# Half-precision edge continuation mask (DRAM scratch, staging and SBUF ring), with the integer iota's scratch space moved

A Trainium2 kernel in raw Bass, reviewed for correctness before it was run.

## The reference

~~~python
import numpy as np
import jax
import jax.numpy as jnp
def _softmax(x, axis=-1):
    return jax.nn.softmax(x, axis=axis)
def _gelu(x):
    return jax.nn.gelu(x, approximate=True)
def _silu(x):
    return jax.nn.silu(x)
def _sigmoid(x):
    return jax.nn.sigmoid(x)
def _layernorm(x, axis=-1, eps=1e-05):
    m = jnp.mean(x, axis=axis, keepdims=True)
    v = jnp.var(x, axis=axis, keepdims=True)
    return (x - m) / jnp.sqrt(v + eps)
def _scatter_add(tgt, idx, src, axis=0):
    return tgt.at[idx].add(src)
def _segment_sum(src, seg, n):
    return jax.ops.segment_sum(src, seg, n)
kernel_name = 'mk_gnn_preln_d4_gnn_r64_479575'
def setup_inputs(seed: int=0):
    np.random.seed(seed)
    _w = jnp.asarray
    def _rec_inputs():
        import jax
        import jax.numpy as jnp
        _gk = jax.random.key(seed)
        x = -0.0001006 + 1 * jax.random.normal(jax.random.fold_in(_gk, 1), (100000, 96), jnp.float32)
        src = jax.random.randint(jax.random.fold_in(_gk, 2), (50000,), 0, 100000, jnp.int32)
        dst = jnp.minimum((100000 * jax.random.uniform(jax.random.fold_in(_gk, 3), (50000,)) ** 2.0).astype(jnp.int32), 99999)
        _o = jnp.argsort(dst, stable=True)
        src = src[_o]
        dst = dst[_o]
        edge_attr_32 = 0.000196303 + 1.00016 * jax.random.normal(jax.random.fold_in(_gk, 12), (50000, 32), jnp.float32)
        edge_attr_96 = jax.random.uniform(jax.random.fold_in(_gk, 13), (50000, 96), jnp.float32, 0.0, 1.11111)
        return (x, src, dst, edge_attr_32, edge_attr_96)
    x, src, dst, edge_attr_32, edge_attr_96 = _rec_inputs()
    def _L0_gnn_setup():
        import jax, jax.numpy as jnp
        import numpy as np
        N, E = (50000, 12500)
        ND, ED = (96, 32)
        def _gelu(x):
            return jax.nn.gelu(x, approximate=False)
        key = jax.random.key(seed)
        ks = jax.random.split(key, 16)
        s = lambda fan_in: 1.0 / np.sqrt(fan_in)
        inp = {'x': jax.random.normal(ks[0], (N, ND), jnp.float32), 'edge_index': jax.random.randint(ks[1], (2, E), 0, N, jnp.int32), 'edge_attr': jax.random.normal(ks[2], (E, ED), jnp.float32), 'mW1': jax.random.uniform(ks[3], (ND + ED, ND), jnp.float32, -s(ND + ED), s(ND + ED)), 'mb1': jnp.zeros((ND,), jnp.float32), 'mW2': jax.random.uniform(ks[4], (ND, ND), jnp.float32, -s(ND), s(ND)), 'mb2': jnp.zeros((ND,), jnp.float32), 'gW1': jax.random.uniform(ks[5], (ND + ED, ND), jnp.float32, -s(ND + ED), s(ND + ED)), 'gb1': jnp.zeros((ND,), jnp.float32), 'gW2': jax.random.uniform(ks[6], (ND, 1), jnp.float32, -s(ND), s(ND)), 'gb2': jnp.zeros((1,), jnp.float32), 'uW1': jax.random.uniform(ks[7], (2 * ND, ND), jnp.float32, -s(2 * ND), s(2 * ND)), 'ub1': jnp.zeros((ND,), jnp.float32), 'uW2': jax.random.uniform(ks[8], (ND, ND), jnp.float32, -s(ND), s(ND)), 'ub2': jnp.zeros((ND,), jnp.float32), 'ln_g': jnp.ones((ND,), jnp.float32), 'ln_b': jnp.zeros((ND,), jnp.float32)}
        return inp
    _L0_gnn_all = _L0_gnn_setup()
    _L0_gnn_in = {k: v for k, v in _L0_gnn_all.items() if k in ('mW1', 'mb1', 'mW2', 'mb2', 'gW1', 'gb1', 'gW2', 'gb2', 'uW1', 'ub1', 'uW2', 'ub2', 'ln_g', 'ln_b')}
    del _L0_gnn_all
    def _L1_gnn_setup():
        import jax, jax.numpy as jnp
        import numpy as np
        N_NODES = 50000
        N_EDGES = 12500
        D = 96
        EDGE_DROP = 0.1
        key = jax.random.key(seed)
        ks = jax.random.split(key, 12)
        d2 = 2 * D
        s1 = 1.0 / np.sqrt(d2)
        s2 = 1.0 / np.sqrt(D)
        h = jax.random.normal(ks[0], (N_NODES, D), dtype=jnp.float32)
        src = jax.random.randint(ks[1], (N_EDGES,), 0, N_NODES, dtype=jnp.int32)
        dst = jax.random.randint(ks[2], (N_EDGES,), 0, N_NODES, dtype=jnp.int32)
        Wm1 = jax.random.uniform(ks[3], (d2, D), jnp.float32, -s1, s1)
        bm1 = jnp.zeros((D,), jnp.float32)
        Wm2 = jax.random.uniform(ks[4], (D, D), jnp.float32, -s2, s2)
        bm2 = jnp.zeros((D,), jnp.float32)
        Wu1 = jax.random.uniform(ks[5], (d2, D), jnp.float32, -s1, s1)
        bu1 = jnp.zeros((D,), jnp.float32)
        Wu2 = jax.random.uniform(ks[6], (D, D), jnp.float32, -s2, s2)
        bu2 = jnp.zeros((D,), jnp.float32)
        keep = 1.0 - EDGE_DROP
        drop_mask = (jax.random.uniform(ks[7], (N_EDGES, D)) < keep).astype(jnp.float32) / keep
        return {'h': h, 'Wm1': Wm1, 'bm1': bm1, 'Wm2': Wm2, 'bm2': bm2, 'Wu1': Wu1, 'bu1': bu1, 'Wu2': Wu2, 'bu2': bu2, 'drop_mask': drop_mask, 'src': src, 'dst': dst}
    _L1_gnn_all = _L1_gnn_setup()
    _L1_gnn_in = {k: v for k, v in _L1_gnn_all.items() if k in ('Wm1', 'bm1', 'Wm2', 'bm2', 'Wu1', 'bu1', 'Wu2', 'bu2')}
    del _L1_gnn_all
    def _L2_gnn_setup():
        import jax, jax.numpy as jnp
        import numpy as np
        N_NODES = 50000
        N_EDGES = 12500
        D_IN = 96
        D_OUT = 96
        key = jax.random.key(seed)
        k1, k2, k3, k4 = jax.random.split(key, 4)
        x = jax.random.normal(k1, (N_NODES, D_IN), dtype=jnp.float32)
        edge_index = jax.random.randint(k2, (2, N_EDGES), 0, N_NODES, dtype=jnp.int64)
        W = jax.random.normal(k3, (D_IN, D_OUT), dtype=jnp.float32) * (1.0 / np.sqrt(D_IN))
        b = jax.random.normal(k4, (D_OUT,), dtype=jnp.float32) * 0.01
        return {'x': x, 'edge_index': edge_index, 'W': W, 'b': b}
    _L2_gnn_all = _L2_gnn_setup()
    _L2_gnn_in = {k: v for k, v in _L2_gnn_all.items() if k in ('W', 'b')}
    del _L2_gnn_all
    def _L3_gnn_setup():
        import jax, jax.numpy as jnp
        import numpy as np
        N_NODES = 50000
        N_EDGES = 12500
        D = 96
        N_LAYERS = 3
        def _gnn_forward(h, src, dst, weights, biases):
            N = h.shape[0]
            ones = jnp.ones(src.shape[0], dtype=h.dtype)
            out_deg = jnp.clip(jax.ops.segment_sum(ones, src, num_segments=N), 1.0)
            in_deg = jnp.clip(jax.ops.segment_sum(ones, dst, num_segments=N), 1.0)
            norm_src = (out_deg ** (-0.5))[:, None]
            norm_dst = (in_deg ** (-0.5))[:, None]
            for W, b in zip(weights, biases):
                x = h * norm_src
                m = jax.ops.segment_sum(x[src], dst, num_segments=N)
                m = m * norm_dst
                h = jax.nn.relu(m @ W + b)
            return h
        key = jax.random.key(seed)
        ks = jax.random.split(key, 3 + 2 * N_LAYERS)
        h = jax.random.normal(ks[0], (N_NODES, D), dtype=jnp.float32)
        src = jax.random.randint(ks[1], (N_EDGES,), 0, N_NODES, dtype=jnp.int64)
        dst = jax.random.randint(ks[2], (N_EDGES,), 0, N_NODES, dtype=jnp.int64)
        inp = {'h': h, 'src': src, 'dst': dst}
        scale = 1.0 / np.sqrt(D)
        for i in range(N_LAYERS):
            inp[f'W{i}'] = jax.random.normal(ks[3 + 2 * i], (D, D), dtype=jnp.float32) * scale
            inp[f'b{i}'] = jnp.zeros((D,), dtype=jnp.float32)
        return inp
    _L3_gnn_all = _L3_gnn_setup()
    _L3_gnn_in = {k: v for k, v in _L3_gnn_all.items() if k in ('W0', 'b0', 'W1', 'b1', 'W2', 'b2')}
    del _L3_gnn_all
    return {'x': x, 'src': src, 'dst': dst, 'edge_attr_32': edge_attr_32, 'edge_attr_96': edge_attr_96, 'L0_gnn_mW1': _L0_gnn_in['mW1'], 'L0_gnn_mb1': _L0_gnn_in['mb1'], 'L0_gnn_mW2': _L0_gnn_in['mW2'], 'L0_gnn_mb2': _L0_gnn_in['mb2'], 'L0_gnn_gW1': _L0_gnn_in['gW1'], 'L0_gnn_gb1': _L0_gnn_in['gb1'], 'L0_gnn_gW2': _L0_gnn_in['gW2'], 'L0_gnn_gb2': _L0_gnn_in['gb2'], 'L0_gnn_uW1': _L0_gnn_in['uW1'], 'L0_gnn_ub1': _L0_gnn_in['ub1'], 'L0_gnn_uW2': _L0_gnn_in['uW2'], 'L0_gnn_ub2': _L0_gnn_in['ub2'], 'L0_gnn_ln_g': _L0_gnn_in['ln_g'], 'L0_gnn_ln_b': _L0_gnn_in['ln_b'], 'L1_gnn_Wm1': _L1_gnn_in['Wm1'], 'L1_gnn_bm1': _L1_gnn_in['bm1'], 'L1_gnn_Wm2': _L1_gnn_in['Wm2'], 'L1_gnn_bm2': _L1_gnn_in['bm2'], 'L1_gnn_Wu1': _L1_gnn_in['Wu1'], 'L1_gnn_bu1': _L1_gnn_in['bu1'], 'L1_gnn_Wu2': _L1_gnn_in['Wu2'], 'L1_gnn_bu2': _L1_gnn_in['bu2'], 'L2_gnn_W': _L2_gnn_in['W'], 'L2_gnn_b': _L2_gnn_in['b'], 'L3_gnn_W0': _L3_gnn_in['W0'], 'L3_gnn_b0': _L3_gnn_in['b0'], 'L3_gnn_W1': _L3_gnn_in['W1'], 'L3_gnn_b1': _L3_gnn_in['b1'], 'L3_gnn_W2': _L3_gnn_in['W2'], 'L3_gnn_b2': _L3_gnn_in['b2']}
def reference(x, src, dst, edge_attr_32, edge_attr_96, L0_gnn_mW1, L0_gnn_mb1, L0_gnn_mW2, L0_gnn_mb2, L0_gnn_gW1, L0_gnn_gb1, L0_gnn_gW2, L0_gnn_gb2, L0_gnn_uW1, L0_gnn_ub1, L0_gnn_uW2, L0_gnn_ub2, L0_gnn_ln_g, L0_gnn_ln_b, L1_gnn_Wm1, L1_gnn_bm1, L1_gnn_Wm2, L1_gnn_bm2, L1_gnn_Wu1, L1_gnn_bu1, L1_gnn_Wu2, L1_gnn_bu2, L2_gnn_W, L2_gnn_b, L3_gnn_W0, L3_gnn_b0, L3_gnn_W1, L3_gnn_b1, L3_gnn_W2, L3_gnn_b2):
    import jax
    import jax.numpy as jnp
    def _L0_gnn_ref(x, edge_index, edge_attr, mW1, mb1, mW2, mb2, gW1, gb1, gW2, gb2, uW1, ub1, uW2, ub2, ln_g, ln_b):
        import jax, jax.numpy as jnp
        import numpy as np
        N, E = (50000, 12500)
        ND, ED = (96, 32)
        def _gelu(x):
            return jax.nn.gelu(x, approximate=False)
        src, dst = (edge_index[0], edge_index[1])
        edge_input = jnp.concatenate([x[src], edge_attr], axis=-1)
        messages = _gelu(edge_input @ mW1 + mb1) @ mW2 + mb2
        gates = jax.nn.sigmoid(_gelu(edge_input @ gW1 + gb1) @ gW2 + gb2)
        aggregated = jax.ops.segment_sum(messages * gates, dst, num_segments=x.shape[0])
        combined = jnp.concatenate([x, aggregated], axis=-1)
        update = _gelu(combined @ uW1 + ub1) @ uW2 + ub2
        h = x + update
        mu = jnp.mean(h, axis=-1, keepdims=True)
        var = jnp.mean(jnp.square(h - mu), axis=-1, keepdims=True)
        return (h - mu) * jax.lax.rsqrt(var + 1e-05) * ln_g + ln_b
    def _L1_gnn_ref(h, Wm1, bm1, Wm2, bm2, Wu1, bu1, Wu2, bu2, drop_mask, src, dst):
        import jax, jax.numpy as jnp
        import numpy as np
        N_NODES = 50000
        N_EDGES = 12500
        D = 96
        EDGE_DROP = 0.1
        n = h.shape[0]
        e = jnp.concatenate([h[src], h[dst]], axis=-1)
        e = jax.nn.relu(e @ Wm1 + bm1) @ Wm2 + bm2
        e = e * drop_mask
        m = jax.ops.segment_sum(e, dst, num_segments=n)
        z = jnp.concatenate([h, m], axis=-1)
        h_new = jax.nn.relu(z @ Wu1 + bu1) @ Wu2 + bu2
        return h_new
    def _L2_gnn_ref(x, edge_index, W, b):
        import jax, jax.numpy as jnp
        import numpy as np
        N_NODES = 50000
        N_EDGES = 12500
        D_IN = 96
        D_OUT = 96
        num_nodes = x.shape[0]
        src, dst = (edge_index[0], edge_index[1])
        messages = x[src] @ W + b
        out = jax.ops.segment_sum(messages, dst, num_segments=num_nodes)
        deg = jax.ops.segment_sum(jnp.ones((dst.shape[0],), dtype=x.dtype), dst, num_segments=num_nodes)
        deg = jnp.clip(deg, 1.0, None)
        return out / deg[:, None]
    def _L3_gnn_ref(h, src, dst, W0, b0, W1, b1, W2, b2):
        import jax, jax.numpy as jnp
        import numpy as np
        N_NODES = 50000
        N_EDGES = 12500
        D = 96
        N_LAYERS = 3
        def _gnn_forward(h, src, dst, weights, biases):
            N = h.shape[0]
            ones = jnp.ones(src.shape[0], dtype=h.dtype)
            out_deg = jnp.clip(jax.ops.segment_sum(ones, src, num_segments=N), 1.0)
            in_deg = jnp.clip(jax.ops.segment_sum(ones, dst, num_segments=N), 1.0)
            norm_src = (out_deg ** (-0.5))[:, None]
            norm_dst = (in_deg ** (-0.5))[:, None]
            for W, b in zip(weights, biases):
                x = h * norm_src
                m = jax.ops.segment_sum(x[src], dst, num_segments=N)
                m = m * norm_dst
                h = jax.nn.relu(m @ W + b)
            return h
        return _gnn_forward(h, src, dst, (W0, W1, W2), (b0, b1, b2))
    edge_index = jnp.stack([src, dst])
    h = jnp.maximum(_layernorm(x, axis=-1), 0.0)
    x = x + _L0_gnn_ref(h, edge_index, edge_attr_32, L0_gnn_mW1, L0_gnn_mb1, L0_gnn_mW2, L0_gnn_mb2, L0_gnn_gW1, L0_gnn_gb1, L0_gnn_gW2, L0_gnn_gb2, L0_gnn_uW1, L0_gnn_ub1, L0_gnn_uW2, L0_gnn_ub2, L0_gnn_ln_g, L0_gnn_ln_b)
    h = jnp.maximum(_layernorm(x, axis=-1), 0.0)
    x = x + _L1_gnn_ref(h, L1_gnn_Wm1, L1_gnn_bm1, L1_gnn_Wm2, L1_gnn_bm2, L1_gnn_Wu1, L1_gnn_bu1, L1_gnn_Wu2, L1_gnn_bu2, edge_attr_96, src, dst)
    h = jnp.maximum(_layernorm(x, axis=-1), 0.0)
    x = x + _L2_gnn_ref(h, edge_index, L2_gnn_W, L2_gnn_b)
    h = jnp.maximum(_layernorm(x, axis=-1), 0.0)
    x = x + _L3_gnn_ref(h, src, dst, L3_gnn_W0, L3_gnn_b0, L3_gnn_W1, L3_gnn_b1, L3_gnn_W2, L3_gnn_b2)
    return x
_drawn_inputs = setup_inputs
def setup_inputs(seed=0):
    import zlib
    import numpy as np
    out = dict(_drawn_inputs(seed))
    spreads = {'L0_gnn_mb1': (0.0, 2.0),
     'L0_gnn_mb2': (0.0, 2.0),
     'L0_gnn_gb1': (0.0, 0.8),
     'L0_gnn_ub1': (0.0, 0.268),
     'L0_gnn_ub2': (0.0, 0.1),
     'L0_gnn_ln_g': (1.0, 0.2),
     'L0_gnn_ln_b': (0.0, 0.1),
     'L1_gnn_bm1': (0.0, 0.8),
     'L1_gnn_bm2': (0.0, 0.8),
     'L1_gnn_bu1': (0.0, 1.215),
     'L1_gnn_bu2': (0.0, 0.499),
     'L3_gnn_b0': (0.0, 0.8),
     'L3_gnn_b1': (0.0, 0.794),
     'L3_gnn_b2': (0.0, 0.8)}
    factors = {'edge_attr_32': 8.0,
     'edge_attr_96': 8.0,
     'L0_gnn_mW1': 8.0,
     'L0_gnn_mW2': 6.809,
     'L0_gnn_gW1': 8.0,
     'L0_gnn_gW2': 8.0,
     'L1_gnn_Wm1': 7.422,
     'L1_gnn_Wm2': 5.83,
     'L2_gnn_b': 64.0,
     'L3_gnn_W0': 4.653,
     'L3_gnn_W1': 3.896,
     'L3_gnn_W2': 2.676}
    for name, (base, spread) in spreads.items():
        noise = np.random.default_rng([zlib.crc32(name.encode()), seed]).standard_normal(out[name].shape)
        drawn = base * np.exp(spread * noise) if base else spread * noise
        out[name] = jnp.asarray(drawn.astype(out[name].dtype))
    for name, factor in factors.items():
        out[name] = (out[name] * factor).astype(out[name].dtype)
    return out
~~~

## The kernel before

This version passed the check below.

Parts that the change does not touch are left out, as marked.

~~~python
from contextlib import ExitStack
import concourse.bass as bass
from concourse import mybir
F32 = mybir.dt.float32
F16 = mybir.dt.float16
I32 = mybir.dt.int32
ALU = mybir.AluOpType
ACT = mybir.ActivationFunctionType
P = 128
D = 96
DA = 32
N = 100000
E = 50000
G = 4
GE = G * P
EG = 98
ET = EG * G
E_PAD = EG * GE
NG = (N + GE - 1) // GE
UNROLL = 6
GI = 2
GT = 3
HI, LO = 98, 1024
LB = EG
FAR = float(1 << 20)
EPS = 1e-5
GUESS = float(0x5F1FFFF9)
NEWTON = 2.38924456
SCALE = 0.703952253
CUBE = (-3 / 8 * SCALE ** 5, 10 / 8 * SCALE ** 3, -15 / 8 * SCALE)
ROOT = 11
NO_NODE, NO_EDGE = -1, -2
assert HI * LO >= N and E_PAD >= E
class Count:
    def __init__(self, sem, base=0):
        self.sem, self.base = sem, base
def need(eng, count, value):
    sem, base = (count.sem, count.base) if isinstance(count, Count) else (count, 0)
    if not isinstance(value, int) or value > 0:
        eng.wait_ge(sem, value + base)
class Group:
    def __init__(self, turn, c):
        self.turn, self.c = turn, c
        self.j = c if turn is None else turn * UNROLL + c
    def shift(self, by):
        return Group(self.turn, self.c + by)
    def at(self, slots):
        return self.c % slots
    def use(self, slots):
        return self.c // slots if self.turn is None else self.turn * (UNROLL // slots) + self.c // slots
def landed(g, slots, dmas=1):
    return 16 * dmas * (g.use(slots) + 1)
def freed(g, slots, dmas=1):
    return 16 * dmas * g.use(slots)
def ended(n, slots, s, dmas=1):
    return 16 * dmas * ((n - s + slots - 1) // slots)
def half(g):
    return g.c // GT % 2
def pipelined(eng, n, stages):
    most = max(stage[1] for stage in stages)
    last = max([n + most] + [stage[2] for stage in stages if len(stage) > 2])
    first = (most + 2 * UNROLL - 1) // UNROLL * UNROLL
    turns = (n - 1 - first) // UNROLL
    def step(g):
        for stage, lag, *always in stages:
            if g.turn is not None or (always and g.c < always[0]) or (not always and 0 <= g.c - lag < n):
                stage(g.shift(-lag))
    for i in range(first):
        step(Group(None, i))
    with eng.Fori(0, turns) as turn:
        for c in range(UNROLL):
            step(Group(turn, first + c))
    for i in range(first + turns * UNROLL, last):
        step(Group(None, i))
def build(nc, a, out):
    with ExitStack() as ctx:
        def sb(name, shape, dt=F32):
            return ctx.enter_context(nc.sbuf_tensor(name, shape, dt))
        def sem(name):
            return ctx.enter_context(nc.semaphore(name))
        def dram(name, shape, dt=F32):
            return nc.dram_tensor(name, shape, dt, kind="Internal").ap()
        srcp = dram("srcp", (E_PAD,), I32)
        dstp = dram("dstp", (E_PAD + 2,), I32)
        goes_d = dram("goes_d", (E_PAD,))
        info_d = dram("info_d", (HI * LO, 2))
        t1 = dram("t1", (E_PAD + N, D))
        t2 = dram("t2", (E_PAD + N + E_PAD, D))
        c1 = dram("c1", (E_PAD + 1, D))
        c2 = dram("c2", (E_PAD + 1, D))
        ident = sb("ident", [P, P])
        before = sb("before", [HI, HI])
        iota_lo = sb("iota_lo", [P, LO], F16)
        iota_hi_i = sb("iota_hi_i", [P, P], I32)
        iota_hi = sb("iota_hi", [P, P], F16)
        home_i = sb("home_i", [HI, LO], I32)
        mw1 = sb("mw1", [D + DA, D])
        gw1 = sb("gw1", [D + DA, D])
        mw2 = sb("mw2", [D + 1, D])
        gw2 = sb("gw2", [D + 1, 1])
        gw2_wide = sb("gw2_wide", [D + 1, D])
        uw1 = sb("uw1", [D, 2, D])
        uw2 = sb("uw2", [D + 1, D])
        wm1 = sb("wm1", [D, 2, D])
        wm2 = sb("wm2", [D + 1, D])
        wu1 = sb("wu1", [D, 2, D])
        wu2 = sb("wu2", [D + 1, D])
        w2 = sb("w2", [D + 1, D + 1])
        w3 = sb("w3", [D, 3, D])
        bias = sb("bias", [D, 5])
        rows = sb("rows", [P, 5, D])
        relu_b2 = sb("relu_b2", [P, D])
        st_s = sb("st_s", [P, ET], I32)
        st_d = sb("st_d", [P, ET], I32)
        st_p = sb("st_p", [P, ET], I32)
        st_goes = sb("st_goes", [P, ET])
        edge_pad = sb("edge_pad", [1, 2], I32)
        blk_i = sb("blk_i", [LB, 3, 4, P], I32)
        cols = sb("cols", [P, 3, ET])
        out_at = sb("out_at", [P, ET])
        is_last = sb("is_last", [P, ET])
        in_tab = sb("in_tab", [P, ET])
        lo_of = sb("lo_of", [P, 2, ET])
        hi_of = sb("hi_of", [P, 2, ET])
        lo_i = sb("lo_i", [P, 2, ET], I32)
        hi_i = sb("hi_i", [P, 2, ET], I32)
        at = sb("at", [P, 7, ET], I32)
        found = sb("found", [P, 2, ET, 2])
        norms_of = sb("norms_of", [P, 2, ET])
        hot_hi = sb("hot_hi", [P, 2, 2, P], F16)
        apart = sb("apart", [P, 2, 2, P])
        deg = sb("deg", [P, ET])
        off = sb("off", [HI, 1])
        idx = sb("idx", [P, 2, 2, GT * G], I32)
        idx_out = sb("idx_out", [P, 2, GT * G], I32)
        got = sb("got", [P, 2, 2, GT * GI, 2])
        now = sb("now", [P, 2, 2, GT * G])
        xs = sb("xs", [P, 6, G, D])
        xd = sb("xd", [P, 6, G, D])
        hot_lo = xd[:].rearrange("p s c d -> p (s c d)")[:, 0:2 * LO].bitcast(F16)\
            .rearrange("p (s w n) -> p s w n", s=2, w=2)
        hs = sb("hs", [P, 3, G, P])
        hd = sb("hd", [P, 6, G, D])
        mv = sb("mv", [P, 3, 3, G, 3])
        var = sb("var", [P, 3 * G])
        guess = sb("guess", [P, 3 * G])
        sq = sb("sq", [P, 2, 3 * G])
        res = sb("res", [P, 2, 3 * G])
        root1 = sb("root1", [P, 3 * G])
        rstd = sb("rstd", [P, 3, 3, G])
        nmr = sb("nmr", [P, 3, 3, G])
        scaled = sb("scaled", [P, 2, 2, GT * G])
        mv_c = sb("mv_c", [P, 2, GT * G, 3])
        rstd_c = sb("rstd_c", [P, 2, GT * G])
        nmr_c = sb("nmr_c", [P, 2, GT * G])
        hsT = sb("hsT", [P, 2, GE])
        hdT = sb("hdT", [P, 6, GE])
        info = hdT[0:HI, 0:4, :].rearrange("p s e -> p (s e)").rearrange("p (l c) -> p l c", c=2)
        m1 = sb("m1", [D + 1, 2, GE])
        g1 = sb("g1", [D + 1, 2, GE])
        u1 = sb("u1", [D + 1, 2, GE])
        v1 = g1
        per_deg = sb("per_deg", [P, 2, G])
        msg = sb("msg", [P, 2, G, D + 1])
        goes = sb("goes", [P, 3, GE])
        iota_lo_i = goes[:, 0:2, :].rearrange("p s e -> p (s e)").bitcast(I32)
        tanh_g = sb("tanh_g", [D, 2, GE])
        msgT = sb("msgT", [D, 2, GE])
        drop = sb("drop", [P, 3, G, D])
        aggT = sb("aggT", [D + 1, 3, GE])
        y = sb("y", [P, 2, G, D])
        yg = sb("yg", [P, 2, G, D])
        yx = sb("yx", [P, G, D])
        xn = sb("xn", [P, 6, G, D])
        blk = xs[0:LB, 0:4, :, :].rearrange("p s c d -> p (s c d)").rearrange("p (k b e) -> p k b e", k=3, b=4)
        xo = sb("xo", [P, 3, G, D])
        oo = sb("oo", [P, 3, G, D])
        degi, cum = (xn[0:HI, :, :, :].rearrange("p s c d -> p (s c d)")[:, i * LO:(i + 1) * LO] for i in range(2))
        has, home = (b[0:HI, :, :, :].rearrange("p s c d -> p (s c d)")[:, 0:LO] for b in (xo, oo))
        dego = hd[0:HI, :, :, :].rearrange("p s c d -> p (s c d)")[:, 0:LO]
        bank = [ctx.enter_context(nc.psum_tensor(f"bank{i}", [P, 512], F32)) for i in range(8)]
        def tok(b, w=D):
            return b[:, 0:G * w].rearrange("p (a c) -> p a c", c=w)
        weights_in = sem("weights_in")
        consts = sem("consts")
        const_step = sem("const_step")
        pad_set = sem("pad_set")
        staged = sem("staged")
        scratch_out = sem("scratch_out")
        blocks_in = sem("blocks_in")
        blk_f = sem("blk_f")
        blk_t = sem("blk_t")
        col_step = sem("col_step")
        hot = sem("hot")
        hot_his = sem("hot_his")
        counted = sem("counted")
        table_step = sem("table_step")
        offs = sem("offs")
        info_out = sem("info_out")
        pool_turn = sem("pool_turn")
        sp_turn = sem("sp_turn")
        nd_made = sem("nd_made")
        ns_made = sem("ns_made")
        dve_turn = sem("dve_turn")
        rows_ready = sem("rows_ready")
        prev_in = sem("prev_in")
        goes_made = sem("goes_made")
        goes_out = sem("goes_out")
        idx_step = sem("idx_step")
        rows_found = sem("rows_found")
        n_weights = [0]
        signals, passed = {}, {}
        def so_far(name):
            if name not in signals:
                signals[name], passed[name] = sem(name), 0
            return Count(signals[name], passed[name])
        def Phase(n, counts, slots):
            made = {}
            for name, per in counts.items():
                made[name] = so_far(name)
                passed[name] = made[name].base + n * per
            for name, (many, dmas, each) in slots.items():
                made[name] = []
                for k in range(many):
                    made[name].append(so_far(f"{name}{k}"))
                    passed[f"{name}{k}"] += ended((n + each - 1) // each, many, k, dmas)
            return made
        def more(name, k, by):
            passed[f"{name}{k}"] += by
        dn = Phase(NG, dict(norm=1, mx=1, my=1, mz=1, t1=1, r1=1, z1=1, g1=1, u1=1, yx=1, xr=1, x1=1, t2=1, r2=1, z2=1,
                            g2=1, u2=1, fin=1, oo=1, norm2=1, norm_y=1),
                   dict(x_in=(6, 1, 1), x1_out=(6, 1, 1), x2_out=(3, 1, 1), o_out=(3, 1, 1), idx_in=(2, 1, GT),
                        got=(2, 2 * GI * GT, GT), kept=(2, 1, GT)))
        dn["root"] = Count(sem("root_dn"))
        gathered = dict(idx_in=(2, 1, GT), xs=(6, G, 1), goes=(3, 1, 1), x_out=(3, 1, 1))
        edge_slots = dict(gathered, xd=(6, G, 1), attr=(3, 1, 1))
        e0 = Phase(EG, dict(mx=1, norm_s=1, norm=1, tr_s=1, tr=1, evac_s=1, evac=1, hid_g=1, hid=1, act_g=1, act=1,
                            tok_g=1, tok=1, gate=1, msg=1, agg=1, z=1, g=1, u=1, y=1, my=1, norm_y=1, yx=1, xb=1, xr=1),
                   edge_slots)
        more("attr", (EG - 1) % 3, 16)
        e0["root"] = Count(sem("root_e0"))
        e1 = Phase(EG, dict(mx=1, norm_s=1, norm=1, tr_s=1, tr=1, evac_s=1, evac=1, hid=1, act=1, tok=1, msg=1, seg=1,
                            agg=1, z=1, g=1, u=1, xr=1), dict(edge_slots, res=(6, 1, 1)))
        more("attr", (EG - 1) % 3, 16)
        e1["root"] = Count(sem("root_e1"))
        conv = []
        for k in range(4):
            slots = dict(gathered)
            if k in (0, 3):
                slots["res"] = (6, 1, 1)
            if k > 0:
                slots["now_in"] = (2, 1, GT)
            if k == 3:
                slots.pop("x_out")
                slots["out_in"] = (2, 1, GT)
                slots["scattered"] = (3, G, 1)
            counts = dict(h=1, seg=1, agg=1, u=1, xr=1)
            if k < 2:
                counts["mx"] = 1
            if k in (0, 3):
                counts["y"] = 1
            conv.append(Phase(EG, counts, slots))
            if k < 2:
                conv[k]["root"] = Count(sem(f"root_c{k}"))
            if k == 1:
                conv[k]["scaled"] = Count(sem("scaled"))
        def node_start(j):
            return min(j * GE, N - GE) if isinstance(j, int) else j * GE
        def is_last_group(g, n):
            return g.turn is None and g.c == n - 1
        def node_view(t, first):
            return t[bass.ds(first, GE), :].rearrange("(p c) d -> p c d", c=G)
        def edge_view(t, first):
            return t[bass.ds(first, GE), :].rearrange("(c p) d -> p c d", p=P)
        attr_dmas_last = 2
        def attr_landed(g):
            both = 16 * (attr_dmas_last - 1) if g.turn is None and g.c == EG - 1 else 0
            return landed(g, 3) + both
        block = ctx.enter_context(nc.Block())
        @block.sync
        def _(sp):
            def load(dst, src):
                sp.dma_start(dst, src).then_inc(weights_in, 16)
                n_weights[0] += 1
            sp.wait_ge(pad_set, 3)
            whole = E // ET
            for st, name in ((st_s, "src"), (st_d, "dst")):
                sp.dma_start(st[0:whole, :], a[name][0:whole * ET].rearrange("(p t) -> p t", t=ET)).then_inc(staged, 16)
                sp.dma_start(st[whole:whole + 1, 0:E - whole * ET],
                             a[name][whole * ET:E].rearrange("(p t) -> p t", p=1)).then_inc(staged, 16)
            sp.wait_ge(staged, 64)
            sp.dma_start(srcp.rearrange("(p t) -> p t", t=ET), st_s[:]).then_inc(scratch_out, 16)
            sp.dma_start(dstp[1:1 + E_PAD].rearrange("(p t) -> p t", t=ET), st_d[:]).then_inc(scratch_out, 16)
            sp.dma_start(dstp[0:1].rearrange("(p t) -> p t", p=1), edge_pad[:, 0:1]).then_inc(scratch_out, 16)
            sp.dma_start(dstp[E_PAD + 1:E_PAD + 2].rearrange("(p t) -> p t", p=1), edge_pad[:, 1:2]).then_inc(scratch_out, 16)
            sp.wait_ge(scratch_out, 64)
            sp.dma_start(st_p[:], dstp[0:E_PAD].rearrange("(p t) -> p t", t=ET)).then_inc(prev_in, 16)
            for k, flat in enumerate((srcp, dstp[1:1 + E_PAD], dstp[2:2 + E_PAD])):
                sp.dma_start(blk_i[:, k, :, :], flat.rearrange("(b t p) -> t b p", t=LB, p=P)).then_inc(blocks_in, 16)
            load(mw1[:], a["L0_gnn_mW1"][:, :])
            load(gw1[:], a["L0_gnn_gW1"][:, :])
            for w, name, b in ((mw2, "L0_gnn_mW2", "L0_gnn_mb2"), (gw2, "L0_gnn_gW2", "L0_gnn_gb2"),
                               (uw2, "L0_gnn_uW2", "L0_gnn_ub2"), (wm2, "L1_gnn_Wm2", "L1_gnn_bm2"),
                               (wu2, "L1_gnn_Wu2", "L1_gnn_bu2")):
                load(w[0:D, :], a[name][:, :])
                load(w[D:D + 1, :], a[b].rearrange("(p c) -> p c", p=1))
            for w, name in ((uw1, "L0_gnn_uW1"), (wm1, "L1_gnn_Wm1"), (wu1, "L1_gnn_Wu1")):
                load(w[:], a[name].rearrange("(h p) c -> p h c", p=D))
            sp.wait_ge(const_step, 1)
            load(w2[0:D, 0:D], a["L2_gnn_W"][:, :])
            load(w2[D:D + 1, 0:D], a["L2_gnn_b"].rearrange("(p c) -> p c", p=1))
            for k in range(3):
                load(w3[:, k, :], a[f"L3_gnn_W{k}"][:, :])
            for k, name in enumerate(("L0_gnn_mb1", "L0_gnn_gb1", "L0_gnn_ub1", "L1_gnn_bm1", "L1_gnn_bu1")):
                load(bias[:, k:k + 1], a[name].rearrange("(p c) -> p c", c=1))
            for k, name in enumerate(("L0_gnn_ln_g", "L0_gnn_ln_b", "L3_gnn_b0", "L3_gnn_b1", "L3_gnn_b2")):
                load(rows[:, k, :], a[name].partition_broadcast(P))
            sp.wait_ge(weights_in, 16 * n_weights[0])
            for c, k in ((c1, 2), (c2, 3)):
                sp.dma_start(c[E_PAD:E_PAD + 1, :], rows[0:1, k, :]).then_inc(rows_ready, 16)
            sp.wait_ge(goes_made, 1)
            sp.dma_start(goes_d.rearrange("(p t) -> p t", t=ET), st_goes[:]).then_inc(goes_out, 16)
            sp.wait_ge(table_step, 7)
            sp.wait_ge(ns_made, 10)
            sp.dma_start(info_d.rearrange("(h l) c -> h (l c)", l=LO), info[:].rearrange("h l c -> h (l c)"))\
                .then_inc(info_out, 16)
            def idx_columns(ph, g, n, per, planes):
                k = per * (GT if g.turn is not None else min(GT, n - g.j))
                sp.dma_start(idx[:, half(g), 0:planes.stop - planes.start, 0:k], at[:, planes, bass.ds(g.j * per, k)])\
                    .then_inc(ph["idx_in"][half(g)].sem, 16)
            def info_idx(g):
                if g.c % GT == 0:
                    need(sp, dn["got"][half(g)], freed(g, 6, 2 * GI * GT))
                    sp.sem_inc(sp_turn, 1)
                    idx_columns(dn, g, NG, GI, slice(0, 2))
            def info_keep(g):
                last = is_last_group(g, NG)
                if g.c % GT == GT - 1 or last:
                    n = g.c % GT + 1
                    need(sp, dn["got"][half(g)], freed(g, 6, 2 * GI * GT) + 16 * 2 * GI * n)
                    sp.sem_inc(sp_turn, 1)
                    sp.dma_start(found[:, :, bass.ds((g.j - n + 1) * GI, n * GI), :].rearrange("p w e c -> p w (e c)"),
                                 got[:, half(g), :, 0:n * GI, :].rearrange("p w e c -> p w (e c)"))\
                        .then_inc(dn["kept"][half(g)].sem, 16)
            def dense_load(g):
                need(sp, dn["xr"], g.j - 5)
                sp.sem_inc(sp_turn, 1)
                sp.dma_start(xd[:, g.at(6), :, :], node_view(a["x"], node_start(g.j))).then_inc(dn["x_in"][g.at(6)].sem, 16)
            def dense_store_x1(g):
                need(sp, dn["x1"], g.j + 1)
                if is_last_group(g, NG):
                    before = g.shift(-1)
                    need(sp, dn["x1_out"][before.at(6)], landed(before, 6))
                sp.sem_inc(sp_turn, 1)
                sp.dma_start(node_view(t1, node_start(g.j) + E_PAD), xn[:, g.at(6), :, :])\
                    .then_inc(dn["x1_out"][g.at(6)].sem, 16)
            def dense_store_x2(g):
                need(sp, dn["oo"], g.j + 1)
                if is_last_group(g, NG):
                    before = g.shift(-1)
                    need(sp, dn["x2_out"][before.at(3)], landed(before, 3))
                    need(sp, dn["o_out"][before.at(3)], landed(before, 3))
                sp.sem_inc(sp_turn, 1)
                sp.dma_start(node_view(t2, node_start(g.j) + E_PAD), xo[:, g.at(3), :, :])\
                    .then_inc(dn["x2_out"][g.at(3)].sem, 16)
                sp.dma_start(node_view(out, node_start(g.j)), oo[:, g.at(3), :, :]).then_inc(dn["o_out"][g.at(3)].sem, 16)
            pipelined(sp, NG, [(info_idx, 0), (dense_load, 1), (info_keep, 6), (dense_store_x1, 8), (dense_store_x2, 11)])
            def gather_idx(ph, planes):
                def load(g):
                    if g.c % GT == 0:
                        for i in range(GT):
                            was = g.shift(i)
                            need(sp, ph["xs"][was.at(6)], freed(was, 6, G))
                            sp.sem_inc(sp_turn, 1)
                            if "xd" in ph:
                                need(sp, ph["xd"][was.at(6)], freed(was, 6, G))
                                sp.sem_inc(sp_turn, 1)
                        idx_columns(ph, g, EG, G, planes)
                return load
            def edge_phase(ph, t, planes, done):
                attr = a["edge_attr_32"] if ph is e0 else a["edge_attr_96"]
                into = hs[:, :, :, D:D + DA] if ph is e0 else drop[:, :, :, :]
                def edge_load(g):
# ... lines 384 to 390 left out
                    sp.sem_inc(sp_turn, 1)
                    first = g.j * GE
                    if is_last_group(g, EG):
                        full = (E - first) // P
# ... lines 395 to 402 left out
                def goes_load(g):
                    need(sp, ph["agg"], g.j - 2)
                    sp.sem_inc(sp_turn, 1)
                    sp.dma_start(goes[0:D, g.at(3), :], goes_d[bass.ds(g.j * GE, GE)].partition_broadcast(D))\
                        .then_inc(ph["goes"][g.at(3)].sem, 16)
                def edge_store(g):
                    need(sp, ph["xr"], g.j + 1)
                    sp.sem_inc(sp_turn, 1)
                    sp.dma_start(edge_view(t, g.j * GE), xo[:, g.at(3), :, :]).then_inc(ph["x_out"][g.at(3)].sem, 16)
                pipelined(sp, EG, [(gather_idx(ph, planes), 0), (edge_load, 3), (goes_load, 5), (edge_store, done)])
            sp.wait_ge(goes_out, 16)
# ... lines 414 to 418 left out
            for k, ph in enumerate(conv):
# ... lines 420 to 423 left out
                def conv_load(g):
                    need(sp, ph["agg"], g.j - 2)
                    sp.sem_inc(sp_turn, 1)
                    if k in (0, 3):
                        need(sp, ph["xr"], g.j - 5)
                        sp.sem_inc(sp_turn, 1)
                    sp.dma_start(goes[:, g.at(3), :], goes_d[bass.ds(g.j * GE, GE)].partition_broadcast(P))\
                        .then_inc(ph["goes"][g.at(3)].sem, 16)
                    if k in (0, 3):
                        first = g.j * GE + (E_PAD + N if k == 3 else 0)
                        sp.dma_start(xd[:, g.at(6), :, :], edge_view(t2, first)).then_inc(ph["res"][g.at(6)].sem, 16)
                def now_load(g):
# ... lines 436 to 453 left out
                def conv_store(g):
                    need(sp, ph["xr"], g.j + 1)
                    sp.sem_inc(sp_turn, 1)
                    t, first = ((t2, E_PAD + N), (c1, 0), (c2, 0))[k]
                    sp.dma_start(edge_view(t, g.j * GE + first), xo[:, g.at(3), :, :])\
                        .then_inc(ph["x_out"][g.at(3)].sem, 16)
                plane = (2, 4, 5, 5)[k]
# ... lines 461 to 476 left out
        def _(pool):
# ... lines 478 to 482 left out
            nc.gpsimd.affine_select(out=before[:], in_=before[:], compare_op=ALU.is_ge, fill=1.0, base=0,
                                    pattern=[[-1, HI]], channel_multiplier=1).then_inc(consts, 1)
            nc.gpsimd.iota(iota_lo_i[:], pattern=[[1, LO]], base=0, channel_multiplier=0).then_inc(consts, 1)
            nc.gpsimd.iota(iota_hi_i[:], pattern=[[1, P]], base=0, channel_multiplier=0).then_inc(consts, 1)
            nc.gpsimd.iota(home_i[:], pattern=[[1, LO]], base=E_PAD, channel_multiplier=LO).then_inc(consts, 1)
            def gather(into, table, indices, done):
                nc.gpsimd.indirect_dma_start(
# ... lines 490 to 527 left out
            for k, ph in enumerate(conv):
# ... lines 529 to 539 left out
                if k == 1:
                    pool.wait_ge(rows_ready, 32)
                t = (t2[0:E_PAD + N, :], t2, c1, c2)[k]
                def conv_gather(g):
                    col = g.c % GT * G
# ... lines 545 to 691 left out
        def _(pe):
# ... lines 693 to 712 left out
            pe.wait_ge(table_step, 2)
            nc.tensor.matmul(bank[5][0:HI, 0:1], before[:], cum[:, LO - 1:LO], start=True, stop=True)\
                .then_inc(offs, 1)
            def products(into, w, x, done):
# ... lines 717 to 846 left out
        def _(dve):
# ... lines 848 to 863 left out
            dve.wait_ge(consts, 7)
            nc.vector.tensor_copy(iota_lo[:], iota_lo_i[:])
            nc.vector.tensor_copy(iota_hi[:], iota_hi_i[:])
            nc.vector.tensor_copy(home[:], home_i[:])
# ... lines 868 to 873 left out
            dve.wait_ge(prev_in, 16)
            nc.vector.tensor_tensor(st_goes[:], st_d[:], st_p[:], ALU.is_equal).then_inc(goes_made, 1)
            dve.wait_ge(goes_made, 1)
            nc.vector.tensor_copy(st_s[:], cols[:, 0, :])
# ... lines 878 to 882 left out
            for which, st in enumerate((st_s, st_d)):
                nc.vector.tensor_single_scalar(lo_i[:, which, :], st[:], LO - 1, ALU.bitwise_and)
                nc.vector.tensor_single_scalar(hi_i[:, which, :], st[:], LO.bit_length() - 1, ALU.arith_shift_right)
            nc.vector.tensor_tensor(is_last[:], is_last[:], in_tab[:], ALU.mult).then_inc(col_step, 1)
            dve.wait_ge(col_step, 5)
# ... lines 888 to 919 left out
            def degree_roots(into, of, scratch, done):
                p, q, r, t = scratch
                v = nc.vector
                def then(ins, step):
                    ins.then_inc(done, 1)
                    dve.wait_ge(done, step)
                then(v.tensor_single_scalar(p.bitcast(I32), of.bitcast(I32), 1, ALU.arith_shift_right), 1)
                then(v.tensor_scalar(q.bitcast(I32), p.bitcast(I32), -1.0, GUESS, ALU.mult, ALU.add), 2)
                then(v.tensor_tensor(p, q, q, ALU.mult), 3)
                then(v.tensor_tensor(r, p, of, ALU.mult), 4)
# ... lines 930 to 936 left out
            degree_roots(info[:, :, 1], dego,
                         [b[0:HI, i * LO:(i + 1) * LO] for b in x_flat[0:2] for i in range(2)], ns_made)
            dve.wait_ge(weights_in, 16 * n_weights[0])
            nc.vector.tensor_scalar(uw1[:, 1, :], uw1[:, 1, :], 0.5, None, ALU.mult)
# ... lines 941 to 947 left out
            def roots(stats, slots, readers, count, before):
# ... lines 949 to 953 left out
                need(dve, count, before + 1)
                v.tensor_scalar(guess_.bitcast(I32), var_.bitcast(I32), -0.5, GUESS, ALU.mult, ALU.add).then_inc(count.sem, 1)
                need(dve, count, before + 2)
                v.tensor_tensor(sq_[0], guess_, guess_, ALU.mult).then_inc(count.sem, 1)
# ... lines 958 to 1028 left out
            def finish_o(g):
                need(dve, dn["o_out"][g.at(3)], freed(g, 3))
                dve.sem_inc(dve_turn, 1)
                need(dve, dn["fin"], g.j + 1)
                nc.vector.tensor_tensor(oo[:, g.at(3), :, :], xo[:, g.at(3), :, :], wide(relu_b2[:]), ALU.add)\
                    .then_inc(dn["oo"].sem, 1)
            def dense_state(g):
                return upto(g, NG, (dn["norm"], g.j - 2), (dn["norm_y"], g.j - 4), (dn["norm2"], g.j - 6),
# ... lines 1037 to 1047 left out
            need(dve, dn["norm2"], NG)
            nc.vector.tensor_scalar(in_tab[:], found[:, 0, :, 0], float(E_PAD), float(E_PAD + N), ALU.is_lt, ALU.mult)\
                .then_inc(rows_found, 1)
            nc.vector.tensor_copy(norms_of[:, 0, :], found[:, 0, :, 1])
            for which in range(2):
                nc.vector.tensor_copy(at[:, 2 + which, :], found[:, which, :, 0])
            nc.vector.tensor_scalar(at[:, 5, :], found[:, 0, :, 0], float(E_PAD), None, ALU.min)
            dve.wait_ge(rows_found, 1)
            nc.vector.tensor_tensor(at[:, 4, :], found[:, 0, :, 0], in_tab[:], ALU.add).then_inc(rows_found, 1)
            def sums_of(ph, source, made, m, done):
                def sums(g):
                    s, before = g.at(3), (g.at(3) + 2) % 3
                    need(dve, made, g.j + 1)
                    need(dve, ph["goes"][s], landed(g, 3))
                    need(dve, done, g.j - 2)
                    dve.sem_inc(dve_turn, 1)
                    need(dve, ph["agg"], g.j)
                    nc.vector.tensor_tensor_scan(aggT[0:m, s, :], goes[0:m, s, :], source(g),
                                                 aggT[0:m, before, GE - 1:GE], ALU.mult, ALU.add)\
                        .then_inc(ph["agg"].sem, 1)
                return sums
            for ph in (e0, e1):
# ... lines 1070 to 1124 left out
                if not first:
                    for s in range(3):
                        need(dve, e0["x_out"][s], ended(EG, 3, s))
                    nc.vector.memset(aggT[:, 2, GE - 1:GE], 0.0).then_inc(idx_step, 1)
                    dve.wait_ge(idx_step, 2)
                of_round = roots_of(ph, edge_state)
# ... lines 1131 to 1140 left out
            for k, ph in enumerate(conv):
                m = D + 1 if k == 0 else D
                before_ph = e1 if k == 0 else conv[k - 1]
                for s in range(3):
                    need(dve, before_ph["x_out"][s], ended(EG, 3, s))
                nc.vector.memset(aggT[:, 2, GE - 1:GE], 0.0).then_inc(idx_step, 1)
                dve.wait_ge(idx_step, 3 + k)
                def row_moments(g):
# ... lines 1149 to 1210 left out
_INS = ['x', 'src', 'dst', 'edge_attr_32', 'edge_attr_96',
# ... lines 1212 to 1216 left out
_OUTS = [((100000, 96), 'float32')]
def kernel(**inputs):
# ... lines 1219 to 1224 left out
    for name in _INS:
        arr = _np.ascontiguousarray(inputs[name])
        arrays[f"in_{name}_dram"] = arr
        aps[name] = nc.dram_tensor(f"in_{name}_dram", arr.shape, _mybir.dt.from_np(arr.dtype), kind="ExternalInput").ap()
    out = nc.dram_tensor("out_0_dram", _OUTS[0][0], _mybir.dt.float32, kind="ExternalOutput").ap()
# ... lines 1230 to 1233 left out
~~~

## The change

The 0/1 mask that tells the segmented scan whether an edge continues the previous edge's destination is kept in fp16 instead of fp32, in `st_goes`, `goes_d` and the three-slot `goes` ring. Zero and one are exact in fp16, so the scan's result is unchanged while the broadcast loads and the SBUF footprint halve. The smaller ring no longer has room for the 1024-wide integer iota used at start-up, so `iota_lo_i` becomes a view of `oo`, which the main pipeline needs only later.

~~~diff
--- before.py
+++ after.py
@@ -81,9 +81,9 @@
         def dram(name, shape, dt=F32):
             return nc.dram_tensor(name, shape, dt, kind="Internal").ap()
         srcp = dram("srcp", (E_PAD,), I32)
         dstp = dram("dstp", (E_PAD + 2,), I32)
-        goes_d = dram("goes_d", (E_PAD,))
+        goes_d = dram("goes_d", (E_PAD,), F16)
         info_d = dram("info_d", (HI * LO, 2))
         t1 = dram("t1", (E_PAD + N, D))
         t2 = dram("t2", (E_PAD + N + E_PAD, D))
         c1 = dram("c1", (E_PAD + 1, D))
@@ -112,9 +112,9 @@
         relu_b2 = sb("relu_b2", [P, D])
         st_s = sb("st_s", [P, ET], I32)
         st_d = sb("st_d", [P, ET], I32)
         st_p = sb("st_p", [P, ET], I32)
-        st_goes = sb("st_goes", [P, ET])
+        st_goes = sb("st_goes", [P, ET], F16)
         edge_pad = sb("edge_pad", [1, 2], I32)
         blk_i = sb("blk_i", [LB, 3, 4, P], I32)
         cols = sb("cols", [P, 3, ET])
         out_at = sb("out_at", [P, ET])
@@ -161,10 +161,9 @@
         u1 = sb("u1", [D + 1, 2, GE])
         v1 = g1
         per_deg = sb("per_deg", [P, 2, G])
         msg = sb("msg", [P, 2, G, D + 1])
-        goes = sb("goes", [P, 3, GE])
-        iota_lo_i = goes[:, 0:2, :].rearrange("p s e -> p (s e)").bitcast(I32)
+        goes = sb("goes", [P, 3, GE], F16)
         tanh_g = sb("tanh_g", [D, 2, GE])
         msgT = sb("msgT", [D, 2, GE])
         drop = sb("drop", [P, 3, G, D])
         aggT = sb("aggT", [D + 1, 3, GE])
@@ -175,8 +174,9 @@
         blk = xs[0:LB, 0:4, :, :].rearrange("p s c d -> p (s c d)").rearrange("p (k b e) -> p k b e", k=3, b=4)
         xo = sb("xo", [P, 3, G, D])
         oo = sb("oo", [P, 3, G, D])
         degi, cum = (xn[0:HI, :, :, :].rearrange("p s c d -> p (s c d)")[:, i * LO:(i + 1) * LO] for i in range(2))
+        iota_lo_i = oo[:].rearrange("p s c d -> p (s c d)")[:, 0:LO].bitcast(I32)
         has, home = (b[0:HI, :, :, :].rearrange("p s c d -> p (s c d)")[:, 0:LO] for b in (xo, oo))
         dego = hd[0:HI, :, :, :].rearrange("p s c d -> p (s c d)")[:, 0:LO]
         bank = [ctx.enter_context(nc.psum_tensor(f"bank{i}", [P, 512], F32)) for i in range(8)]
         def tok(b, w=D):
~~~

## The check

The check is the build for the chip, then a run in the instruction-level simulator with its race detector on. The run must end, and the outputs must be finite and agree with the reference within bounds. The ways it can end:

A. it passes
B. a data race: two accesses to the same memory (SBUF, PSUM or DRAM) that nothing orders, a PSUM bank conflict among them
C. a semaphore race: a wait that different increments can meet, or an increment or clear that is not ordered with a wait and can change what the wait sees
D. deadlock or hang: instructions wait on each other for ever, whether the build finds the cycle, the simulator stops, or the run times out
E. NaN or inf turns up in an output or on the way
F. wrong values: finite, but they differ from the reference by more than the check allows
G. a read of memory that was never written or still holds another tile's data, or an access out of bounds
H. the build refuses the kernel: no space, an operand or instruction that the hardware rules do not allow, or a check of the builder such as low-precision accumulation
I. the chip stops the program with an error

## The review, before the run

**Least trusted place: the new home of `iota_lo_i`.** It covers `oo` columns 0 to 1023 on all 128 partitions. `home` is the same 1024 columns of `oo` on partitions 0 to 97, so the two views overlap byte for byte there.

- Pool writes `iota_lo_i` with `.then_inc(consts, 1)`, and DVE runs `dve.wait_ge(consts, 7)` before touching either view. The Pool write is therefore ordered before both DVE accesses.
- DVE then issues `tensor_copy(iota_lo[:], iota_lo_i[:])`, the `iota_hi` copy and `tensor_copy(home[:], home_i[:])`. The first reads `oo` and the third overwrites it, with no semaphore between them.
- This is a write after read on one in-order engine, two instructions apart. The first copy has streamed its input before the third starts writing. The stale-data hazard the Trainium skill reports on the Vector page is the other direction, a read after a write.
- In program order the values are right: the iota is consumed before `home` replaces it.
- The old placement in `goes` had no such overlap. A detector that demands a semaphore for every same-engine conflict would report this pair.
- The visible `dve.wait_ge(goes_made, 1)` does not settle the question. It guards the later overwrite of `st_d`, but it may also cover the read of `cols`.

**Later use of `oo`.** `finish_o` writes `oo` on DVE in the dense pipeline, long after the table steps and their waits. Partitions 98 to 127, which only the iota touches, are read once before that. Safe.

**Size and shape of the view.** `oo` holds 3·4·96 = 1152 fp32 per partition, and 1024 are needed. The bitcast is 4 bytes to 4 bytes, and the name is defined after `oo` and before any use. The fp16 ring has 1536 elements, or 3072 bytes, so the 4096-byte iota did have to move.

**Mask production.** `tensor_tensor(st_goes[:], st_d[:], st_p[:], ALU.is_equal)` compares ids below 2^24, where fp32 comparison is exact. It writes 0 or 1, exact in fp16. The output is in SBUF, so the PSUM write-width rule does not apply.

**DMA dtypes.** `st_goes`, `goes_d` and `goes` all change together, so neither the store nor the broadcast loads cast. That matters because the loads are issued from SP, and the DMA page of the Trainium skill allows casts only from GpSimd. E_PAD = 98·512 = 50176 = 128·392 still matches the store. A group's row is 512·2 = 1024 contiguous bytes, and no descriptor count grows.

**Ring ordering.** The loads still wait on `ph["agg"]` at `g.j - 2` for three slots, and the scan still waits on `landed(g, 3)`. Increment counts are unchanged, since the number of DMAs is the same.

**Scan operands.** `tensor_tensor_scan` now takes an fp16 multiplier, an fp32 source and an fp32 carry, and writes fp32 `aggT`. VectorE computes in fp32 and converts inputs on read, so the running sum loses nothing. No low-precision accumulator is created. A builder rule that both inputs share a dtype is conceivable, but nothing shown states one.

**Uninitialised reads.** The edge phases load `goes[0:D]`; the convolution phases load all 128 partitions, and their scan reads `D + 1` at most. The old iota filled only slots 0 and 1, so no reader could have relied on it for slot 2.

**Space and deadlock.** SBUF use falls, and no wait or increment is added or removed.

**Numerics.** A mask of 0 and 1 gives the same products, so the outputs should match the previous version.

The only open point is whether the unsynchronised same-engine write after read on `oo` counts as a race. Engine order makes it safe in effect, which tips the balance toward a pass.

A 55%, B 34%, C 1%, D 1%, E 1%, F 2%, G 1%, H 4%, I 1%

Forecast: A

## The result

The version failed with a data race.

~~~text
RaceCondition: Single-core race (core 0)
WRITE(oo) without proper synchronization with prior op READ(oo) which is DVE instruction #18, but this WRITE is only synchronized with DVE instructions through #3.
Prior Instruction I-12174 : DVE TensorCopy wait:S[consts]>=7 out=[dt.float16@iota_lo_set:[[1024, 128], [1, 1024]]] in=[dt.int32@oo_set:[[1152, 128], [1, 1024]]] 
Current Instruction I-12176 : DVE TensorCopy out=[dt.float32@oo_set:[[1152, 98], [1, 1024]]] in=[dt.int32@home_i_set:[[1024, 98], [1, 1024]]] 
~~~

## The repair

A later version passed the same check. Against the failing version:

~~~diff
--- before.py
+++ after.py
@@ -169,19 +169,19 @@
         aggT = sb("aggT", [D + 1, 3, GE])
         y = sb("y", [P, 2, G, D])
         yg = sb("yg", [P, 2, G, D])
         yx = sb("yx", [P, G, D])
         xn = sb("xn", [P, 6, G, D])
         blk = xs[0:LB, 0:4, :, :].rearrange("p s c d -> p (s c d)").rearrange("p (k b e) -> p k b e", k=3, b=4)
         xo = sb("xo", [P, 3, G, D])
         oo = sb("oo", [P, 3, G, D])
         degi, cum = (xn[0:HI, :, :, :].rearrange("p s c d -> p (s c d)")[:, i * LO:(i + 1) * LO] for i in range(2))
-        iota_lo_i = oo[:].rearrange("p s c d -> p (s c d)")[:, 0:LO].bitcast(I32)
+        iota_lo_i = hd[:].rearrange("p s c d -> p (s c d)")[:, 1024:1024 + LO].bitcast(I32)
         has, home = (b[0:HI, :, :, :].rearrange("p s c d -> p (s c d)")[:, 0:LO] for b in (xo, oo))
         dego = hd[0:HI, :, :, :].rearrange("p s c d -> p (s c d)")[:, 0:LO]
         bank = [ctx.enter_context(nc.psum_tensor(f"bank{i}", [P, 512], F32)) for i in range(8)]
         def tok(b, w=D):
             return b[:, 0:G * w].rearrange("p (a c) -> p a c", c=w)
         weights_in = sem("weights_in")
         consts = sem("consts")
         const_step = sem("const_step")
         pad_set = sem("pad_set")
~~~

## Why

**The fault.** The failing version gives two start-up views the same bytes of `oo`.

- `iota_lo_i = oo[:].rearrange("p s c d -> p (s c d)")[:, 0:LO].bitcast(I32)` covers columns 0 to 1023 on 128 partitions.
- `home`, from `has, home = (b[0:HI, :, :, :]...[:, 0:LO] for b in (xo, oo))`, covers columns 0 to 1023 on partitions 0 to 97.

The Vector engine then runs three instructions in a row:

- `nc.vector.tensor_copy(iota_lo[:], iota_lo_i[:])` reads `oo`.
- `nc.vector.tensor_copy(iota_hi[:], iota_hi_i[:])` touches neither view.
- `nc.vector.tensor_copy(home[:], home_i[:])` writes `oo`.

`dve.wait_ge(consts, 7)` stands before all three. It orders the Pool's iota write ahead of them. None of the three lines carries a `then_inc`, and no wait stands between the first and the third, so no semaphore tells the third that the first has finished reading.

**The message.** The prior instruction I-12174 is the first copy: it carries `wait:S[consts]>=7`, reads `oo_set:[[1152, 128], [1, 1024]]` as int32 and writes `iota_lo_set`. The current instruction I-12176 is the third copy: it writes `oo_set:[[1152, 98], [1, 1024]]` from `home_i_set`. The row step 1152 is 3·4·96, and 98 partitions is `HI`.

The numbers 12174 and 12176 fit one instruction between them. The read is "DVE instruction #18", and the write is "only synchronized with DVE instructions through #3". Here the checker asks for a semaphore between a read and a later conflicting write even on one in-order engine. The printed lines do not show which wait gives the #3.

**Why the old version passed.** There `iota_lo_i` lay in `goes`, so the `home` copy wrote a different tensor.

**The repair.** The only changed line is `iota_lo_i = hd[:].rearrange("p s c d -> p (s c d)")[:, 1024:1024 + LO].bitcast(I32)`. `hd` holds 6·4·96 = 2304 fp32 per partition, so columns 1024 to 2047 fit. `dego` uses columns 0 to 1023 of `hd`, so those two views are disjoint. `home` stays in `oo`, which the iota no longer touches.

The conflict itself is gone, so this cures the race rather than hiding it. The passing run supports that, and also that no later writer of `hd` is unordered with the iota read.

**What has nothing to do with it.** The repaired version keeps `goes_d`, `st_goes` and `goes` in `F16` and passes. So the narrower mask, its DMAs and the fp16 scan operand are sound under this check. They only caused the move: a `goes` row shrank to 3·512·2 = 3072 bytes, and the iota needs 4096.

**Not settled.** The message names one race, and no output values are printed for the failing version. Keeping both views in `oo` and placing a `then_inc` on the first copy with a matching wait before the `home` copy should also satisfy the checker; not run.

## On a chip

No harm on a chip is shown. The Trainium skill's Vector page measures the opposite hazard, a same-engine read after a write, as stale without a semaphore and as clean with one intervening Vector instruction. It reports no measurement of a write after a read between two instructions, so that the `iota_hi` copy in between makes this pair harmless is an inference.

## The review in hindsight

The review found the exact pair of instructions and the missing semaphore, and gave B 34%, but chose A. The step that went wrong is "Engine order makes it safe in effect, which tips the balance toward a pass." The check includes a race detector, so the question was whether anything it counts orders the two accesses, not whether the values would come out right.

Before that, "The first copy has streamed its input before the third starts writing" was asserted without support. The Vector page warns that an instruction which is not held may start before the previous one's drain ends.

The code offered a hint. `dve.wait_ge(goes_made, 1)` directly follows the only printed instruction that increments `goes_made`, a Vector one, so the kernel waits on its own engine. That instruction reads `st_d` and `st_p`. The review itself took the wait to guard the later overwrite of `st_d`, which would be a write after a read of just this kind, and then set it aside. The lines that would confirm that reading are not printed.

It also noted that the old placement in `goes` had no such overlap. A new overlap with no new wait, in a kernel that synchronises by hand, should have outweighed the argument from engine order.

## What to carry to other kernels

When scratch space moves to another buffer, list every view already carved from that buffer and compare partitions, columns and time of use, including views used only at start-up. In a kernel with hand-written semaphores, check each read followed by an overlapping write on the same engine for a wait between them; for this race detector, program order on the Vector engine did not count, even with an instruction between. Where there is room, disjoint columns remove the conflict between the two views without a new semaphore for that pair; other users of the chosen columns must still be checked.
